# A change to a kernel

A Trainium2 kernel in raw Bass. Each change is traced through the code before it is run; then its result is given, and at the end why.

## The inputs

The reference program's inputs, by name, type and shape:

~~~text
x: float32 [8, 256, 1024]
itok_B_0_2: int32 [8]
condB_thresholds: float32 [8]
condB_deltas: float32 [8]
condB_zeropoints: float32 [8]
itok_B_3_7: int32 [8]
L0_cond_W: float32 [1024, 1024]
L0_cond_lora_A: float32 [5, 1024, 32]
L0_cond_lora_B_w: float32 [1024, 32]
L2_cond_weight: float32 [8, 1024, 1024]
L3_cond_A: float32 [8, 1024, 16]
L3_cond_B: float32 [8, 16, 1024]
~~~

## The kernel

This version passes the check below.

~~~python
from contextlib import ExitStack
import concourse.bass as bass
import numpy as np
from concourse import mybir
ALU = mybir.AluOpType
ACT = mybir.ActivationFunctionType
F32 = mybir.dt.float32
F32R = mybir.dt.float32r
F8 = mybir.dt.float8e5
I8 = mybir.dt.int8
I32 = mybir.dt.int32
P = 128
B, S, D = 8, 256, 1024
T = D // P
BW = T * S
HW = BW // 2
CW = BW // 4
HALF = T // 2
QUAD = 32
R0 = 32
R3 = 16
G = 8
TOP_LEVEL = 63.0
ROUND = 12582912.0
CANDS = 3
MASKS = 2
SLOTS = 2
CHUNKS = 3
STEEP = 2.0 ** 60
PARTS = (0, 4, 6, 8)
WARM = 14
LAST_ORDER = (0, 3, 1, 2)
UNITS = ((0, 0, HW), (0, HW, HW)) + tuple((b, 0, BW) for b in range(1, B - 1))\
    + tuple((B - 1, first * S, (end - first) * S) for first, end in zip(PARTS, PARTS[1:]))
LAST = len(UNITS) - len(PARTS) + 1
ORDER = (0, 2, 1, 3, 4, 6, 5, 7)
AHEAD = (21, 28, 36, 43, 50, 57, 64, 64)
ADDED = 2
def build(nc, x, labels, adapters, thresholds, deltas, zeropoints, w0, a0, b0, w2, b3, a3, out):
    with ExitStack() as ctx:
        def sb(name, shape, dt):
            return ctx.enter_context(nc.sbuf_tensor(name, shape, dt))
        def ps(name, shape):
            return ctx.enter_context(nc.psum_tensor(name, shape, F32))
        def sem(name):
            return ctx.enter_context(nc.semaphore(name))
        w0_hi = sb("w0_hi", [P, T, T * P], F32R)
        w0_lo = sb("w0_lo", [P, T, T * P], F32R)
        w2_sb = sb("w2_sb", [P, CHUNKS, 2, T * P], F32)
        x_raw = sb("x_raw", [P, BW], F32)
        x_hi = sb("x_hi", [P, 2, BW], F32R)
        x_lo = sb("x_lo", [P, 2, BW], F32R)
        x2 = sb("x2", [P, SLOTS, BW], F32)
        quant = sb("quant", [P, BW], F32)
        magnitude = sb("magnitude", [P, BW], F32)
        cand = sb("cand", [P, CANDS, BW], F32)
        mask = sb("mask", [P, MASKS, BW], F8)
        x3 = sb("x3", [P, BW], F32)
        a0_raw = sb("a0_raw", [P, T, R0], F32)
        b0_split = sb("b0_split", [P, D], F32R)
        low_split = sb("low_split", [P, 2, S], F32R)
        low_parts = sb("low_parts", [P, S], F32)
        b3_sb = sb("b3_sb", [P, T, 2 * QUAD], F32)
        bx_parts = sb("bx_parts", [P, S], F32)
        a3_raw = sb("a3_raw", [P, D], F32)
        a3_split = sb("a3_split", [P, D], F32R)
        bx_split = sb("bx_split", [P, S], F32R)
        ident = sb("ident", [P, P], F32)
        fold = sb("fold", [P, QUAD], F32)
        low_sum = sb("low_sum", [P, P], F32)
        bx_sum = sb("bx_sum", [P, P], F32)
        table_warmup = sb("table_warmup", [P, 1], F32)
        thr = sb("thr", [P, G], F32)
        delta = sb("delta", [P, G], F32)
        zp = sb("zp", [P, G], F32)
        sorted_thr = sb("sorted_thr", [P, G], F32)
        thr_bias = sb("thr_bias", [P, G], F32)
        inv_delta = sb("inv_delta", [P, G], F32)
        top = sb("top", [P, G], F32)
        lower = sb("lower", [P, G], F32)
        upper = sb("upper", [P, G], F32)
        not_bx_hi = sb("not_bx_hi", [P, 1], F32)
        not_a3_hi = sb("not_a3_hi", [P, 1], F32)
        label_ids = sb("label_ids", [1, B], I32)
        adapter_ids = sb("adapter_ids", [1, B], I32)
        l0_ps = ps("l0_ps", [P, 2, HW])
        l2_ps = ps("l2_ps", [P, 2, CW])
        l3_ps = ps("l3_ps", [P, CW])
        bx_ps = ps("bx_ps", [P, CW])
        ids_loaded = sem("ids_loaded")
        params_loaded = sem("params_loaded")
        b0_loaded = sem("b0_loaded")
        w0_loaded = [sem(f"w0_loaded{o}") for o in range(T)]
        x_loaded = [sem(f"x_loaded{h}") for h in range(2)]
        x_quarter_loaded = sem("x_quarter_loaded")
        w0_half_loaded = sem("w0_half_loaded")
        a0_loaded = sem("a0_loaded")
        w2_loaded = [sem(f"w2_loaded{q}") for q in range(4)]
        b3_loaded = sem("b3_loaded")
        a3_loaded = sem("a3_loaded")
        out_stored = [sem(f"out_stored{q}") for q in range(4)]
        ident_zeroed = sem("ident_zeroed")
        ident_ready = sem("ident_ready")
        sums_zeroed = sem("sums_zeroed")
        sums_ready = sem("sums_ready")
        fold_ready = sem("fold_ready")
        param_step = sem("param_step")
        marks_ready = sem("marks_ready")
        diag_added = sem("diag_added")
        w0_hi_done = sem("w0_hi_done")
        w0_split_done = sem("w0_split_done")
        b0_hi_done = sem("b0_hi_done")
        b0_split_done = sem("b0_split_done")
        x_hi_done = sem("x_hi_done")
        x_split_done = sem("x_split_done")
        x_neg_done = sem("x_neg_done")
        x_added = sem("x_added")
        low_done = sem("low_done")
        low_parts_done = sem("low_parts_done")
        low_sum_done = sem("low_sum_done")
        low_hi_done = sem("low_hi_done")
        low_split_done = sem("low_split_done")
        l0_done = sem("l0_done")
        x0_done = sem("x0_done")
        mag_done = sem("mag_done")
        rounded = sem("rounded")
        masked = sem("masked")
        scaled = sem("scaled")
        clipped = sem("clipped")
        merged = sem("merged")
        x2_done = sem("x2_done")
        l2_done = sem("l2_done")
        x3_done = sem("x3_done")
        a3_hi_done = sem("a3_hi_done")
        a3_split_done = sem("a3_split_done")
        bx_done = sem("bx_done")
        bx_parts_done = sem("bx_parts_done")
        bx_sum_done = sem("bx_sum_done")
        bx_hi_done = sem("bx_hi_done")
        bx_split_done = sem("bx_split_done")
        l3_done = sem("l3_done")
        out_done = sem("out_done")
        last_out_done = sem("last_out_done")
        def units_of(b):
            return [u for u, unit in enumerate(UNITS) if unit[0] == b]
        def x2_count(b):
            return units_of(b)[-1] + 1
        def x2_unit(u):
            b, first, n = UNITS[u]
            return x2[:, b % SLOTS, first:first + n]
        def l2_bank(b, q):
            if b == B - 1:
                return l0_ps[:, q // 2, (q % 2) * CW:(q % 2 + 1) * CW]
            return l2_ps[:, q % 2, :]
        def l3_bank(b, q):
            if b == B - 1:
                return l0_ps[:, q // 2, (q % 2) * CW:(q % 2 + 1) * CW]
            return (l3_ps[:, :], l2_ps[:, 0, :], l2_ps[:, 1, :], bx_ps[:, :])[q]
        def bx_whole(b):
            return bx_ps[:, S:2 * S] if b < B - 1 else bx_ps[:, 0:S]
        def w0_stage(n):
            return w2_sb[:, n // 2 % CHUNKS, n % 2, :]
        def w2_tile(b, o):
            if b == B - 1 and o >= T - 2:
                return x_raw[:, (o % 2) * T * P:(o % 2 + 1) * T * P]
            return w2_sb[:, (4 * b + o // 2) % CHUNKS, o % 2, :]
        def x0_halves(u):
            b, first, n = UNITS[u]
            return 2 * b + (first + n + HW - 1) // HW
        def x_pieces(b, h):
            return 2 * b + h + 2
        def w0_pieces(n):
            return n + 2
        block = ctx.enter_context(nc.Block())
        @block.sync
        def _(sp):
            def load_x(b):
                for h in range(2):
                    cols = slice(h * HW, (h + 1) * HW)
                    sp.dma_start(x_raw[:, cols], x[b, :, cols]).then_inc(x_loaded[h], 16)
            def load_a0(b):
                label = sp.value_load(label_ids[0:1, b:b + 1], min_val=0, max_val=a0.shape[0] - 1)
                sp.dma_start(a0_raw[:, :, :].rearrange("p k r -> p (k r)"),
                             a0[bass.ds(label, 1)].rearrange("l p w -> p (l w)")).then_inc(a0_loaded, 16)
            def load_w0(n):
                if n >= 2 * CHUNKS:
                    sp.wait_ge(w0_split_done, w0_pieces(n - 2 * CHUNKS))
                sp.dma_start(w0_stage(n), w0[ORDER[n]]).then_inc(w0_loaded[n], 16)
            def adapter_of(b):
                return sp.value_load(adapter_ids[0:1, b:b + 1], min_val=0, max_val=b3.shape[0] - 1)
            def load_w2(b, q, adapter):
                c = 4 * b + q
                if b == B - 1 and q == 3:
                    sp.wait_ge(x_added, 16 * (b - ADDED + 1))
                    sp.wait_ge(low_done, B)
                    dst = x_raw[:, :]
                else:
                    if c < CHUNKS:
                        sp.wait_ge(w0_split_done, w0_pieces((7, 3, 5)[q]))
                    else:
                        sp.wait_ge(l2_done, c - CHUNKS + 1)
                    dst = w2_sb[:, c % CHUNKS, :, :].rearrange("p o w -> p (o w)")
                sp.dma_start(dst, w2[bass.ds(adapter, 1), q].rearrange("l p o w -> p (l o) w")
                             .rearrange("p o w -> p (o w)")).then_inc(w2_loaded[q], 16)
            def load_adapter(b, adapter):
                if b == 0:
                    sp.wait_ge(b0_split_done, 1)
                else:
                    sp.wait_ge(bx_done, b)
                    sp.wait_ge(a3_split_done, b)
                sp.dma_start(b3_sb[:, :, :].rearrange("p k r -> p (k r)"),
                             b3[bass.ds(adapter, 1)].rearrange("l p w -> p (l w)")).then_inc(b3_loaded, 16)
                sp.dma_start(a3_raw[:, :], a3[bass.ds(adapter, 1)].rearrange("l r w -> r (l w)"))\
                  .then_inc(a3_loaded, 16)
            def load_batch(b):
                if b <= ADDED:
                    sp.wait_ge(x_split_done, x_pieces(b - 1, 1))
                else:
                    sp.wait_ge(x_added, 16 * (b - ADDED))
                sp.wait_ge(low_done, b)
                load_x(b)
                load_a0(b)
            def store(b, q):
                if b < B - 1:
                    sp.wait_ge(out_done, b * 4 + q + 1)
                elif q == 3:
                    sp.wait_ge(last_out_done, 1)
                else:
                    sp.wait_ge(out_done, b * 4 + q + 1)
                sp.dma_start(out[b, q], x3[:, q * CW:(q + 1) * CW]).then_inc(out_stored[q], 16)
            sp.dma_start(x_raw[:, 0:CW], x[0, :, 0:CW]).then_inc(x_quarter_loaded, 16)
            sp.dma_start(w0_stage(0)[:, 0:CW], w0[0, :, 0:CW]).then_inc(w0_half_loaded, 16)
            sp.dma_start(x_raw[:, CW:HW], x[0, :, CW:HW]).then_inc(x_loaded[0], 16)
            sp.dma_start(w0_stage(0)[:, CW:2 * CW], w0[0, :, CW:2 * CW]).then_inc(w0_loaded[0], 16)
            sp.dma_start(x_raw[:, HW:BW], x[0, :, HW:BW]).then_inc(x_loaded[1], 16)
            sp.dma_start(label_ids[:, :], labels.rearrange("(a n) -> a n", a=1)).then_inc(ids_loaded, 16)
            sp.dma_start(adapter_ids[:, :], adapters.rearrange("(a n) -> a n", a=1)).then_inc(ids_loaded, 16)
            for n in range(1, 5):
                load_w0(n)
            sp.wait_ge(ids_loaded, 2 * 16)
            load_a0(0)
            for q in range(4):
                sp.dma_start(a3_raw[q * QUAD:(q + 1) * QUAD, :], b0).then_inc(b0_loaded, 16)
            load_w0(5)
            for dst, src in ((thr, thresholds), (delta, deltas), (zp, zeropoints)):
                sp.dma_start(dst[:, :], src.rearrange("(a n) -> a n", a=1).to_broadcast([P, G]))\
                  .then_inc(params_loaded, 16)
            load_w0(6)
            load_w0(7)
            load_batch(1)
            adapter = adapter_of(0)
            for q in (1, 2, 0):
                load_w2(0, q, adapter)
            load_adapter(0, adapter)
            load_batch(2)
            load_batch(3)
            for s in range(1, B + 1):
                if s < B:
                    load_w2(s - 1, 3, adapter)
                if s < B:
                    adapter = adapter_of(s)
                    for q in range(3):
                        load_w2(s, q, adapter)
                        if q == 1 and s + 3 < B:
                            load_batch(s + 3)
                    if s == B - 1:
                        load_w2(s, 3, adapter)
                    load_adapter(s, adapter)
                for q in range(4) if s < B else LAST_ORDER:
                    store(s - 1, q)
            for q in range(4):
                sp.wait_ge(out_stored[q], 16 * B)
        @block.gpsimd
        def _(pool):
            pool.memset(ident[:, :], 0.0).then_inc(ident_zeroed, 1)
            pool.wait_ge(ident_zeroed, 1)
            pool.affine_select(out=ident[:, :], in_=ident[:, :], compare_op=ALU.not_equal, fill=1.0,
                               base=0, pattern=[[-1, P]], channel_multiplier=1).then_inc(ident_ready, 1)
            pool.memset(low_sum[:, :], 0.0).then_inc(sums_zeroed, 1)
            pool.memset(bx_sum[:, :], 0.0).then_inc(sums_zeroed, 1)
            pool.wait_ge(sums_zeroed, 2)
            pool.wait_ge(fold_ready, 1)
            pool.tensor_copy(low_sum[:, 0:2 * QUAD].rearrange("p (q r) -> p q r", q=2),
                             fold[:, :].unsqueeze(1).to_broadcast([P, 2, QUAD])).then_inc(sums_ready, 1)
            pool.tensor_copy(low_sum[:, 3 * QUAD:4 * QUAD], fold[:, :]).then_inc(sums_ready, 1)
            pool.tensor_copy(bx_sum[:, 0:3 * R3].rearrange("p (q r) -> p q r", q=3),
                             fold[:, 0:R3].unsqueeze(1).to_broadcast([P, 3, R3])).then_inc(sums_ready, 1)
            def add_x(b):
                pool.wait_ge(x_neg_done, 2 * (b - ADDED + 1))
                pool.dma_start(x_lo[:, b % 2, :], x_raw[:, :], accum_op=ALU.add).then_inc(x_added, 16)
            for b in range(ADDED, B):
                add_x(b)
        @block.scalar
        def _(act):
            def split_w0(n):
                act.wait_ge(diag_added, n + 1)
                act.activation(w0_hi[:, ORDER[n], :], w0_stage(n), ACT.Copy).then_inc(w0_hi_done, 1)
            def split_first_w0(h):
                cols = slice(h * CW, (h + 1) * CW)
                if h == 0:
                    act.wait_ge(diag_added, 1)
                else:
                    act.wait_ge(w0_loaded[0], 16)
                act.activation(w0_hi[:, 0, cols], w0_stage(0)[:, cols], ACT.Copy).then_inc(w0_hi_done, 1)
            def split_first_x(h):
                cols = slice(h * CW, (h + 1) * CW)
                act.wait_ge((x_quarter_loaded, x_loaded[0])[h], 16)
                act.activation(x_hi[:, 0, cols], x_raw[:, cols], ACT.Copy).then_inc(x_hi_done, 1)
            def split_x(b, h):
                cols = slice(h * HW, (h + 1) * HW)
                act.wait_ge(x_loaded[h], (b + 1) * 16)
                if b > 1:
                    act.wait_ge(l0_done, 2 * (b - 1))
                act.activation(x_hi[:, b % 2, cols], x_raw[:, cols], ACT.Copy).then_inc(x_hi_done, 1)
            def negate_x(b, h):
                cols = slice(h * HW, (h + 1) * HW)
                act.wait_ge(x_hi_done, x_pieces(b, h))
                act.activation(x_lo[:, b % 2, cols], x_hi[:, b % 2, cols].bitcast(F32), ACT.Copy, scale=-1.0)\
                   .then_inc(x_neg_done, 1)
            def split_batch(b):
                split_x(b, 0)
                split_x(b, 1)
                if b >= ADDED:
                    negate_x(b, 0)
                    negate_x(b, 1)
            def drain_low(b):
                act.wait_ge(low_done, b + 1)
                if b > 0:
                    act.wait_ge(low_sum_done, b)
                act.activation(low_parts[:, :], bx_ps[:, 0:S], ACT.Copy).then_inc(low_parts_done, 1)
            def low_rank_hi(b):
                act.wait_ge(low_sum_done, b + 1)
                if b > 1:
                    act.wait_ge(l0_done, 2 * (b - 1))
                act.activation(low_split[:, b % 2, :], bx_ps[:, S:2 * S], ACT.Copy).then_inc(low_hi_done, 1)
            def drain_l0(b, h):
                act.wait_ge(l0_done, 2 * b + h + 1)
                if b >= SLOTS:
                    act.wait_ge(x3_done, 4 * (b - SLOTS) + 4)
                act.activation(x2[:, b % SLOTS, h * HW:(h + 1) * HW], l0_ps[:, h, :], ACT.Copy).then_inc(x0_done, 1)
            def split_a3(b):
                act.wait_ge(a3_loaded, (b + 1) * 16)
                if b > 0:
                    act.wait_ge(l3_done, 4 * b)
                act.activation(a3_split[:, :], a3_raw[:, :], ACT.Copy).then_inc(a3_hi_done, 1)
            def drain_bx(b):
                act.wait_ge(bx_done, b + 1)
                if b > 0:
                    act.wait_ge(bx_sum_done, b)
                act.activation(bx_parts[:, :], bx_ps[:, 0:S], ACT.Copy).then_inc(bx_parts_done, 1)
            def split_bx(b):
                if b < B - 1:
                    act.wait_ge(bx_sum_done, b + 1)
                else:
                    act.wait_ge(bx_done, b + 1)
                if b > 0:
                    act.wait_ge(l3_done, 4 * b)
                act.activation(bx_split[:, :], bx_whole(b), ACT.Copy).then_inc(bx_hi_done, 1)
            def take_magnitude(u):
                b, first, n = UNITS[u]
                act.wait_ge(x0_done, x0_halves(u))
                if u > 0:
                    act.wait_ge(merged, (u - 1) * G + 1)
                    act.wait_ge(masked, u * (G - 1))
                act.activation(magnitude[:, 0:n], x2_unit(u), ACT.Abs).then_inc(mag_done, 1)
            def candidate(u, j):
                b, first, n = UNITS[u]
                c = u * G + j
                k = G - 1 - j
                if j == 0:
                    act.wait_ge(x0_done, x0_halves(u))
                if c >= CANDS:
                    act.wait_ge(merged, c - CANDS + 1)
                act.activation(cand[:, c % CANDS, 0:n], x2_unit(u), ACT.Identity, bias=ROUND,
                               scale=inv_delta[:, k:k + 1]).then_inc(rounded, 1)
            def test(u, j):
                n = UNITS[u][2]
                m = u * (G - 1) + j - 1
                k = G - 1 - j
                if m >= MASKS:
                    before, i = divmod(m - MASKS, G - 1)
                    act.wait_ge(merged, before * G + i + 2)
                act.activation(mask[:, m % MASKS, 0:n], magnitude[:, 0:n], ACT.Relu, bias=thr_bias[:, k:k + 1],
                               scale=STEEP, saturate=False).then_inc(masked, 1)
            def between(u, j):
                s = UNITS[u][0]
                if u == 0:
                    if j == 1:
                        split_batch(1)
                    if j == 3:
                        drain_l0(0, 1)
                        drain_low(1)
                    if j == 4:
                        low_rank_hi(1)
                    if j == 6:
                        split_batch(2)
                elif u == 1:
                    if j == 1:
                        drain_l0(1, 0)
                    if j == 4:
                        drain_l0(1, 1)
                        drain_low(2)
                    if j == 5:
                        low_rank_hi(2)
                elif s < B - 1:
                    if j == 1 and s + 2 < B:
                        split_batch(s + 2)
                    if j == 3:
                        split_a3(s - 1)
                        if s + 2 < B:
                            drain_low(s + 2)
                    if j == 4 and s + 2 < B:
                        low_rank_hi(s + 2)
                    if j == 7:
                        drain_bx(s - 1)
                        drain_l0(s + 1, 0)
                        split_bx(s - 1)
                        if s + 1 < B - 1:
                            drain_l0(s + 1, 1)
                elif u == LAST:
                    if j == 2:
                        split_a3(s - 1)
                    if j == 3:
                        drain_l0(s, 1)
                elif u == LAST + 2:
                    if j == 5:
                        drain_bx(s - 1)
                    if j == 6:
                        split_bx(s - 1)
            def quantise(u):
                candidate(u, 0)
                take_magnitude(u)
                candidate(u, 1)
                act.wait_ge(mag_done, u + 1)
                for j in range(1, G):
                    test(u, j)
                    if j + 1 < G:
                        candidate(u, j + 1)
                    between(u, j)
            act.wait_ge(ident_ready, 1)
            act.activation(table_warmup[:, :], ident[:, 0:1], ACT.Abs)
            for h in range(2):
                split_first_x(h)
                split_first_w0(h)
            split_x(0, 1)
            for n in range(1, 5):
                split_w0(n)
            drain_low(0)
            act.wait_ge(b0_loaded, 4 * 16)
            act.activation(b0_split[:, :], a3_raw[:, :], ACT.Copy, scale=0.5).then_inc(b0_hi_done, 1)
            split_w0(5)
            low_rank_hi(0)
            split_w0(6)
            split_w0(7)
            drain_l0(0, 0)
            act.wait_ge(param_step, 6)
            for u in range(len(UNITS)):
                quantise(u)
            split_a3(B - 1)
            split_bx(B - 1)
            act.wait_ge(l3_done, 4 * (B - 1) + LAST_ORDER.index(3) + 1)
            act.activation(x3[:, 3 * CW:4 * CW], l3_bank(B - 1, 3), ACT.Copy).then_inc(last_out_done, 1)
        @block.vector
        def _(dve):
            def add_diag(n):
                o = ORDER[n]
                if n == 0:
                    dve.wait_ge(w0_half_loaded, 16)
                else:
                    dve.wait_ge(w0_loaded[n], 16)
                d = w0_stage(n)[:, o * P:(o + 1) * P]
                dve.tensor_tensor(d, d, ident[:, :], ALU.add).then_inc(diag_added, 1)
            def split_w0(n):
                o = ORDER[n]
                dve.wait_ge(w0_hi_done, w0_pieces(n))
                dve.tensor_tensor(w0_lo[:, o, :], w0_stage(n), w0_hi[:, o, :].bitcast(F32),
                                  ALU.subtract).then_inc(w0_split_done, 1)
            def split_first_w0(h):
                cols = slice(h * CW, (h + 1) * CW)
                dve.wait_ge(w0_hi_done, h + 1)
                dve.tensor_tensor(w0_lo[:, 0, cols], w0_stage(0)[:, cols], w0_hi[:, 0, cols].bitcast(F32),
                                  ALU.subtract).then_inc(w0_split_done, 1)
            def split_first_x(h):
                cols = slice(h * CW, (h + 1) * CW)
                dve.wait_ge(x_hi_done, h + 1)
                dve.tensor_tensor(x_lo[:, 0, cols], x_raw[:, cols], x_hi[:, 0, cols].bitcast(F32),
                                  ALU.subtract).then_inc(x_split_done, 1)
            def split_x(b, h):
                cols = slice(h * HW, (h + 1) * HW)
                dve.wait_ge(x_hi_done, x_pieces(b, h))
                dve.tensor_tensor(x_lo[:, b % 2, cols], x_raw[:, cols], x_hi[:, b % 2, cols].bitcast(F32),
                                  ALU.subtract).then_inc(x_split_done, 1)
            def low_rank_lo(b):
                rows = slice(3 * QUAD, 4 * QUAD)
                dve.wait_ge(low_hi_done, b + 1)
                dve.tensor_tensor(low_split[rows, b % 2, :], bx_ps[rows, S:2 * S], low_split[rows, b % 2, :].bitcast(F32),
                                  ALU.subtract).then_inc(low_split_done, 1)
            def split_a3(b):
                dve.wait_ge(a3_hi_done, b + 1)
                dve.scalar_tensor_tensor(a3_split[:, :], a3_split[:, :].bitcast(F32), not_a3_hi[:, 0:1], a3_raw[:, :],
                                         ALU.mult, ALU.add).then_inc(a3_split_done, 1)
            def split_bx(b):
                dve.wait_ge(bx_hi_done, b + 1)
                dve.scalar_tensor_tensor(bx_split[:, :], bx_split[:, :].bitcast(F32), not_bx_hi[:, 0:1], bx_whole(b),
                                         ALU.mult, ALU.add).then_inc(bx_split_done, 1)
            def drain_l2(b, q):
                cols = slice(q * CW, (q + 1) * CW)
                if b > 0:
                    dve.wait_ge(out_stored[q], 16 * b)
                dve.wait_ge(l2_done, b * 4 + q + 1)
                dve.tensor_tensor(x3[:, cols], l2_bank(b, q), x2[:, b % SLOTS, cols], ALU.add).then_inc(x3_done, 1)
            def finish(b, q):
                cols = slice(q * CW, (q + 1) * CW)
                dve.wait_ge(l3_done, b * 4 + (q if b < B - 1 else LAST_ORDER.index(q)) + 1)
                dve.tensor_tensor(x3[:, cols], l3_bank(b, q), x3[:, cols], ALU.add).then_inc(out_done, 1)
            def scale(u, j):
                n = UNITS[u][2]
                c = u * G + j
                k = G - 1 - j
                t = cand[:, c % CANDS, 0:n]
                dve.wait_ge(rounded, c + 1)
                dve.tensor_scalar(t, t, -ROUND, delta[:, k:k + 1], ALU.add, ALU.mult).then_inc(scaled, 1)
            def clip(u, j):
                n = UNITS[u][2]
                c = u * G + j
                k = G - 1 - j
                t = cand[:, c % CANDS, 0:n]
                dve.wait_ge(scaled, c + 1)
                dve.tensor_scalar(t, t, lower[:, k:k + 1], upper[:, k:k + 1], ALU.max, ALU.min).then_inc(clipped, 1)
            def merge(u, j):
                n = UNITS[u][2]
                c = u * G + j
                y = quant[:, 0:n]
                t = cand[:, c % CANDS, 0:n]
                dve.wait_ge(clipped, c + 1)
                if j == 0:
                    dve.wait_ge(mag_done, u + 1)
                    if u > 0:
                        dve.wait_ge(x2_done, u)
                    dve.scalar_tensor_tensor(y, magnitude[:, 0:n], sorted_thr[:, G - 1:G], t, ALU.is_gt, ALU.mult)\
                        .then_inc(merged, 1)
                else:
                    m = u * (G - 1) + j - 1
                    dve.wait_ge(masked, m + 1)
                    dve.wait_ge(merged, c)
                    dve.copy_predicated(y, mask[:, m % MASKS, 0:n].bitcast(I8), t).then_inc(merged, 1)
            def between(u, j):
                s = UNITS[u][0]
                if u == 0:
                    if j == 1:
                        split_x(1, 0)
                        split_x(1, 1)
                    if j == 4:
                        low_rank_lo(1)
                elif u == 1:
                    if j == 5:
                        low_rank_lo(2)
                elif s < B - 1:
                    if j == 1:
                        drain_l2(s - 1, 0)
                    if j == 2:
                        drain_l2(s - 1, 1)
                    if j == 3:
                        split_a3(s - 1)
                    if j == 4:
                        drain_l2(s - 1, 2)
                        if s + 2 < B:
                            low_rank_lo(s + 2)
                    if j == 5:
                        drain_l2(s - 1, 3)
                    if j == 7:
                        split_bx(s - 1)
                elif u == LAST:
                    if j == 2:
                        split_a3(s - 1)
                    if j in (3, 5):
                        drain_l2(s - 1, j // 4)
                elif u == LAST + 1:
                    if j in (0, 3):
                        drain_l2(s - 1, 2 + j // 3)
                else:
                    if j == 7:
                        split_bx(s - 1)
            def quantise(u):
                scale(u, 0)
                clip(u, 0)
                for j in range(G):
                    if j + 1 < G:
                        scale(u, j + 1)
                    merge(u, j)
                    if j + 1 < G:
                        clip(u, j + 1)
                    between(u, j)
                dve.wait_ge(merged, (u + 1) * G)
                dve.tensor_tensor(x2_unit(u), x2_unit(u), quant[:, 0:UNITS[u][2]], ALU.add).then_inc(x2_done, 1)
                if 0 < UNITS[u][0] < B - 1:
                    for q in range(4):
                        finish(UNITS[u][0] - 1, q)
            dve.wait_ge(ident_ready, 1)
            for mark, low in ((not_bx_hi, slice(QUAD, 2 * QUAD)), (not_a3_hi, slice(R3, 2 * R3))):
                dve.tensor_reduce(mark[:, :], ident[:, :].rearrange("p (g c) -> p g c", g=2)[:, :, low],
                                  mybir.AxisListType.XY, ALU.add, negate=True).then_inc(marks_ready, 1)
            dve.tensor_reduce(fold[:, :], ident[:, :].rearrange("p (g r) -> p r g", g=4),
                              mybir.AxisListType.X, ALU.add).then_inc(fold_ready, 1)
            split_first_x(0)
            add_diag(0)
            split_first_w0(0)
            split_first_x(1)
            split_first_w0(1)
            add_diag(1)
            split_x(0, 1)
            add_diag(2)
            split_w0(1)
            add_diag(3)
            split_w0(2)
            add_diag(4)
            split_w0(3)
            split_w0(4)
            add_diag(5)
            rows = slice(QUAD, 2 * QUAD)
            dve.wait_ge(b0_hi_done, 1)
            dve.scalar_tensor_tensor(b0_split[rows, :], a3_raw[rows, :], 0.5,
                                     b0_split[rows, :].bitcast(F32), ALU.mult, ALU.subtract).then_inc(b0_split_done, 1)
            dve.wait_ge(params_loaded, 3 * 16)
            dve.max(sorted_thr[:, :], thr[:, :]).then_inc(param_step, 1)
            dve.reciprocal(inv_delta[:, :], delta[:, :]).then_inc(param_step, 1)
            dve.tensor_scalar(top[:, :], zp[:, :], -1.0, TOP_LEVEL, ALU.mult, ALU.add).then_inc(param_step, 1)
            dve.scalar_tensor_tensor(lower[:, :], zp[:, :], -1.0, delta[:, :], ALU.mult, ALU.mult)\
                .then_inc(param_step, 1)
            add_diag(6)
            split_w0(5)
            dve.wait_ge(param_step, 3)
            dve.tensor_tensor(upper[:, :], top[:, :], delta[:, :], ALU.mult).then_inc(param_step, 1)
            dve.tensor_scalar(thr_bias[:, :], sorted_thr[:, :], -STEEP, None, ALU.mult).then_inc(param_step, 1)
            low_rank_lo(0)
            add_diag(7)
            split_w0(6)
            split_w0(7)
            dve.wait_ge(param_step, 6)
            dve.wait_ge(marks_ready, 2)
            for u in range(len(UNITS)):
                quantise(u)
            b = B - 1
            for q in range(4):
                finish(b - 1, q)
            split_a3(b)
            for q in range(4):
                drain_l2(b, q)
            split_bx(b)
            for q in LAST_ORDER:
                if q != 3:
                    finish(b, q)
        @block.tensor
        def _(pe):
            def main0(b, o):
                h = o // HALF
                dst = l0_ps[:, h, (o % HALF) * S:(o % HALF + 1) * S]
                n = ORDER.index(o)
                if o == h * HALF and b > 0:
                    pe.wait_ge(x0_done, 2 * (b - 1) + h + 1)
                parts = ((0, 2), (2, 4), (4, 8)) if b == 0 and o == 0 else ((0, 4), (4, 8))
                for first, end in parts:
                    if b == 0 and o == 0:
                        pe.wait_ge(w0_hi_done, 1 if first < HALF else 2)
                        pe.wait_ge(x_split_done, (first + 2) // 2)
                    elif b == 0:
                        pe.wait_ge(w0_hi_done, w0_pieces(n))
                    elif o == 0 and b < ADDED:
                        pe.wait_ge(x_split_done, x_pieces(b, first // HALF))
                    elif o == 0:
                        pe.wait_ge(x_added, 16 * (b - ADDED + 1))
                    for w, v in ((w0_hi, x_hi), (w0_hi, x_lo), (w0_lo, x_hi)):
                        if b == 0 and w is w0_lo:
                            pe.wait_ge(w0_split_done, w0_pieces(n) if o > 0 or first == HALF else 1)
                        for k in range(first, end):
                            nc.tensor.matmul(dst, w[:, o, k * P:(k + 1) * P], v[:, b % 2, k * S:(k + 1) * S],
                                             start=(o % 2 == 0 and v is x_hi and w is w0_hi and k == 0), stop=False)
            def close0(b, o):
                h = o // HALF
                dst = l0_ps[:, h, (o % HALF) * S:(o % HALF + 1) * S]
                if o == 0:
                    pe.wait_ge(low_split_done, b + 1)
                    if b == 0:
                        pe.wait_ge(b0_split_done, 1)
                last = nc.tensor.matmul(dst, b0_split[:, o * P:(o + 1) * P], low_split[:, b % 2, :], start=False,
                                        stop=(o % 2 == 1))
                if o in (HALF - 1, T - 1):
                    last.then_inc(l0_done, 1)
            def low_rank0(b, after):
                for h in range(2):
                    pe.wait_ge(x_loaded[h], (b + 1) * 16)
                if b == 0:
                    pe.wait_ge(x_quarter_loaded, 16)
                pe.wait_ge(a0_loaded, (b + 1) * 16)
                if after > 0:
                    pe.wait_ge(out_done, 4 * after)
                for k in range(T):
                    rows = slice(k % 4 * QUAD, (k % 4 + 1) * QUAD)
                    last = nc.tensor.matmul(bx_ps[rows, 0:S], a0_raw[:, k, :], x_raw[:, k * S:(k + 1) * S],
                                            start=(k < 4), stop=(k >= 4))
                last.then_inc(low_done, 1)
            def sum_low(b):
                pe.wait_ge(sums_ready, 3)
                pe.wait_ge(low_parts_done, b + 1)
                nc.tensor.matmul(bx_ps[:, S:2 * S], low_sum[:, :], low_parts[:, :], start=True, stop=True)\
                  .then_inc(low_sum_done, 1)
            def tile0(n):
                b, i = divmod(n, T)
                o = ORDER[i]
                if i == 0 and 0 < b < 3:
                    low_rank0(b, 0)
                main0(b, o)
                if b > 2 or i >= HALF:
                    close0(b, o)
                else:
                    if b == 0 and i == 1:
                        low_rank0(b, 0)
                    if i == (2 if b == 0 else 1):
                        sum_low(b)
                    if i == HALF - 1:
                        for done in ORDER[:HALF]:
                            close0(b, done)
            def layer2(b, q):
                pe.wait_ge(w2_loaded[q], (b + 1) * 16)
                if q == 0:
                    pe.wait_ge(x2_done, x2_count(b))
                    if b > 0:
                        pe.wait_ge(out_done, 4 * b - 1)
                else:
                    if q > 1:
                        pe.wait_ge(x3_done, b * 4 + q - 1)
                for i in range(2):
                    o = 2 * q + i
                    for k in range(T):
                        last = nc.tensor.matmul(l2_bank(b, q)[:, i * S:(i + 1) * S], w2_tile(b, o)[:, k * P:(k + 1) * P],
                                                x2[:, b % SLOTS, k * S:(k + 1) * S], start=(k == 0), stop=(k == T - 1))
                last.then_inc(l2_done, 1)
            def last_layer2(part, quarters=range(4)):
                b = B - 1
                if part == 0:
                    pe.wait_ge(x0_done, 2 * B)
                pe.wait_ge(x2_done, LAST + part + 1)
                for q in quarters:
                    if part == 0:
                        pe.wait_ge(w2_loaded[q], (b + 1) * 16)
                    for i in range(2):
                        o = 2 * q + i
                        for k in range(PARTS[part], PARTS[part + 1]):
                            last = nc.tensor.matmul(l2_bank(b, q)[:, i * S:(i + 1) * S],
                                                    w2_tile(b, o)[:, k * P:(k + 1) * P],
                                                    x2[:, b % SLOTS, k * S:(k + 1) * S],
                                                    start=(i == 0 and k == 0), stop=(i == 1 and k == T - 1))
                    if part == len(PARTS) - 2:
                        last.then_inc(l2_done, 1)
            def low_rank3(b, q):
                if q == 0:
                    pe.wait_ge(b3_loaded, (b + 1) * 16)
                    pe.wait_ge(low_split_done, min(b + 4, B))
                    if b == B - 1:
                        pe.wait_ge(out_done, 4 * b)
                pe.wait_ge(x3_done, b * 4 + q + 1)
                n = 4 if b < B - 1 else 2
                w = P // n
                for k in (2 * q, 2 * q + 1):
                    rows = slice(k % n * w, (k % n + 1) * w)
                    last = nc.tensor.matmul(bx_ps[rows, 0:S], b3_sb[:, k, 0:w], x3[:, k * S:(k + 1) * S],
                                            start=(k < n), stop=(k >= T - n))
                if q == 3:
                    last.then_inc(bx_done, 1)
            def sum_bx(b):
                pe.wait_ge(bx_parts_done, b + 1)
                nc.tensor.matmul(bx_ps[:, S:2 * S], bx_sum[:, :], bx_parts[:, :], start=True, stop=True)\
                  .then_inc(bx_sum_done, 1)
            def layer3(b, q):
                if q == 0:
                    pe.wait_ge(bx_split_done, b + 1)
                    pe.wait_ge(a3_split_done, b + 1)
                on_x3 = b == B - 1 and q == 3
                for i in range(2):
                    o = 2 * q + i
                    last = nc.tensor.matmul(l3_bank(b, q)[:, i * S:(i + 1) * S], a3_split[:, o * P:(o + 1) * P],
                                            bx_split[:, :], start=not on_x3, stop=not on_x3 or i == 1)
                last.then_inc(l3_done, 1)
            pe.wait_ge(ident_ready, 1)
            for i in range(WARM):
                nc.tensor.matmul(l3_ps[:, 0:P], ident[:, :], ident[:, :], start=True, stop=True)
            for n in range(AHEAD[0]):
                tile0(n)
            for s in range(1, B - 1):
                for q in range(4):
                    if s + 2 < B:
                        if q == 2:
                            low_rank0(s + 2, s - 1)
                        if q == 3:
                            sum_low(s + 2)
                    layer2(s - 1, q)
                for i, n in enumerate(range(AHEAD[s - 1], AHEAD[s])):
                    tile0(n)
                    if i == 2:
                        for q in range(4):
                            low_rank3(s - 1, q)
                    if i == 3:
                        sum_bx(s - 1)
                    if i == 4:
                        for q in range(4):
                            layer3(s - 1, q)
            for q in range(4):
                layer2(B - 2, q)
            last_layer2(0)
            for q in range(4):
                low_rank3(B - 2, q)
            last_layer2(1, (0,))
            sum_bx(B - 2)
            last_layer2(1, (1, 2, 3))
            for q in range(4):
                layer3(B - 2, q)
            last_layer2(2)
            for q in range(4):
                low_rank3(B - 1, q)
            for i in range(2):
                nc.tensor.matmul(l3_bank(B - 1, 3)[:, i * S:(i + 1) * S], ident[:, :],
                                 x3[:, (T - 2 + i) * S:(T - 1 + i) * S], start=(i == 0), stop=False)
            for q in LAST_ORDER:
                layer3(B - 1, q)
def kernel(x, itok_B_0_2, condB_thresholds, condB_deltas, condB_zeropoints, itok_B_3_7, L0_cond_W,
           L0_cond_lora_A, L0_cond_lora_B_w, L2_cond_weight, L3_cond_A, L3_cond_B):
    import concourse.bacc as bacc
    from concourse.bass_utils import run_bass_kernel_spmd
    def tiles_of_weights(w):
        w = np.asarray(w)
        lead = w.shape[:-2]
        n = len(lead)
        w = w.reshape(*lead, T, P, T, P)
        return np.ascontiguousarray(w.transpose(*range(n), n, n + 3, n + 2, n + 1)).reshape(*lead, T, P, T * P)
    x = np.asarray(x)
    b3 = np.asarray(L3_cond_B).reshape(-1, R3, T, P).transpose(0, 3, 2, 1)
    b3 = np.concatenate([b3] * 3 + [np.zeros_like(b3)], axis=3)
    a3 = np.asarray(L3_cond_A).transpose(0, 2, 1)
    a3 = np.concatenate(([a3] * 3 + [np.zeros_like(a3)]) * 2, axis=1)
    arrays = {
        "x": x.reshape(B, S, T, P).transpose(0, 3, 2, 1).reshape(B, P, BW),
        "labels": np.asarray(itok_B_0_2),
        "adapters": np.asarray(itok_B_3_7),
        "thresholds": np.asarray(condB_thresholds),
        "deltas": np.asarray(condB_deltas),
        "zeropoints": np.asarray(condB_zeropoints),
        "w0": tiles_of_weights(L0_cond_W),
        "a0": np.asarray(L0_cond_lora_A).reshape(-1, T, P, R0).transpose(0, 2, 1, 3).reshape(-1, P, T * R0),
        "b0": np.asarray(L0_cond_lora_B_w).T,
        "w2": tiles_of_weights(L2_cond_weight).reshape(-1, 4, 2, P, T * P).transpose(0, 1, 3, 2, 4),
        "b3": b3.reshape(-1, P, T * 2 * QUAD),
        "a3": a3,
    }
    arrays = {name: np.ascontiguousarray(a) for name, a in arrays.items()}
    nc = bacc.Bacc("TRN2", target_bir_lowering=False, num_devices=1, dynamic_dma_scratch_size=1024)
    args = [nc.dram_tensor(name, a.shape, mybir.dt.from_np(a.dtype), kind="ExternalInput").ap()
            for name, a in arrays.items()]
    out = nc.dram_tensor("out", (B, 4, P, CW), F32, kind="ExternalOutput").ap()
    build(nc, *args, out)
    got = run_bass_kernel_spmd(nc, [arrays], core_ids=[0]).results[0]["out"]
    return np.ascontiguousarray(got.reshape(B, 4, P, 2, S).transpose(0, 4, 1, 3, 2)).reshape(B, S, D)
~~~

## The check

Each version is built for the chip and then run in the instruction-level simulator with its race detector on. The run must end, and the outputs must be finite and agree with the reference within bounds. A version can fail by a data race, a semaphore race, a deadlock, NaN or inf, wrong values, a read of memory that it has not written, or a refusal by the build. The simulator fills memory that was never written with NaN and refuses most reads of bytes that still belong to an earlier tile.

## Change 1, to the kernel above

~~~diff
--- before.py
+++ after.py
@@ -34,7 +34,7 @@
     + tuple((B - 1, first * S, (end - first) * S) for first, end in zip(PARTS, PARTS[1:]))
 LAST = len(UNITS) - len(PARTS) + 1
 ORDER = (0, 2, 1, 3, 4, 6, 5, 7)
-AHEAD = (21, 28, 36, 43, 50, 57, 64, 64)
+AHEAD = (22, 29, 36, 43, 50, 57, 64, 64)
 ADDED = 2
 def build(nc, x, labels, adapters, thresholds, deltas, zeropoints, w0, a0, b0, w2, b3, a3, out):
     with ExitStack() as ctx:
@@ -168,7 +168,7 @@
             b, first, n = UNITS[u]
             return 2 * b + (first + n + HW - 1) // HW
         def x_pieces(b, h):
-            return 2 * b + h + 2
+            return 2 * b + h + 3
         def w0_pieces(n):
             return n + 2
         block = ctx.enter_context(nc.Block())
@@ -283,8 +283,9 @@
             pool.tensor_copy(low_sum[:, 0:2 * QUAD].rearrange("p (q r) -> p q r", q=2),
                              fold[:, :].unsqueeze(1).to_broadcast([P, 2, QUAD])).then_inc(sums_ready, 1)
             pool.tensor_copy(low_sum[:, 3 * QUAD:4 * QUAD], fold[:, :]).then_inc(sums_ready, 1)
-            pool.tensor_copy(bx_sum[:, 0:3 * R3].rearrange("p (q r) -> p q r", q=3),
-                             fold[:, 0:R3].unsqueeze(1).to_broadcast([P, 3, R3])).then_inc(sums_ready, 1)
+            for half in range(2):
+                pool.tensor_copy(bx_sum[:, half * P // 2:half * P // 2 + 3 * R3].rearrange("p (q r) -> p q r", q=3),
+                                 fold[:, 0:R3].unsqueeze(1).to_broadcast([P, 3, R3])).then_inc(sums_ready, 1)
             def add_x(b):
                 pool.wait_ge(x_neg_done, 2 * (b - ADDED + 1))
                 pool.dma_start(x_lo[:, b % 2, :], x_raw[:, :], accum_op=ALU.add).then_inc(x_added, 16)
@@ -304,7 +305,7 @@
                 act.activation(w0_hi[:, 0, cols], w0_stage(0)[:, cols], ACT.Copy).then_inc(w0_hi_done, 1)
             def split_first_x(h):
                 cols = slice(h * CW, (h + 1) * CW)
-                act.wait_ge((x_quarter_loaded, x_loaded[0])[h], 16)
+                act.wait_ge((x_quarter_loaded, x_loaded[0], x_loaded[1], x_loaded[1])[h], 16)
                 act.activation(x_hi[:, 0, cols], x_raw[:, cols], ACT.Copy).then_inc(x_hi_done, 1)
             def split_x(b, h):
                 cols = slice(h * HW, (h + 1) * HW)
@@ -390,10 +391,14 @@
                     if j == 3:
                         drain_l0(0, 1)
                         drain_low(1)
-                    if j == 4:
+                    if j == 5:
+                        split_x(2, 0)
                         low_rank_hi(1)
                     if j == 6:
-                        split_batch(2)
+                        split_x(2, 1)
+                    if j == 7:
+                        negate_x(2, 0)
+                        negate_x(2, 1)
                 elif u == 1:
                     if j == 1:
                         drain_l0(1, 0)
@@ -442,12 +447,13 @@
             for h in range(2):
                 split_first_x(h)
                 split_first_w0(h)
-            split_x(0, 1)
+            split_first_x(2)
+            split_first_x(3)
             for n in range(1, 5):
                 split_w0(n)
-            drain_low(0)
             act.wait_ge(b0_loaded, 4 * 16)
             act.activation(b0_split[:, :], a3_raw[:, :], ACT.Copy, scale=0.5).then_inc(b0_hi_done, 1)
+            drain_low(0)
             split_w0(5)
             low_rank_hi(0)
             split_w0(6)
@@ -550,7 +556,7 @@
                     if j == 1:
                         split_x(1, 0)
                         split_x(1, 1)
-                    if j == 4:
+                    if j == 5:
                         low_rank_lo(1)
                 elif u == 1:
                     if j == 5:
@@ -607,8 +613,9 @@
             split_first_w0(0)
             split_first_x(1)
             split_first_w0(1)
+            split_first_x(2)
             add_diag(1)
-            split_x(0, 1)
+            split_first_x(3)
             add_diag(2)
             split_w0(1)
             add_diag(3)
@@ -658,7 +665,7 @@
                 n = ORDER.index(o)
                 if o == h * HALF and b > 0:
                     pe.wait_ge(x0_done, 2 * (b - 1) + h + 1)
-                parts = ((0, 2), (2, 4), (4, 8)) if b == 0 and o == 0 else ((0, 4), (4, 8))
+                parts = ((0, 2), (2, 4), (4, 6), (6, 8)) if b == 0 and o == 0 else ((0, 4), (4, 8))
                 for first, end in parts:
                     if b == 0 and o == 0:
                         pe.wait_ge(w0_hi_done, 1 if first < HALF else 2)
@@ -671,7 +678,7 @@
                         pe.wait_ge(x_added, 16 * (b - ADDED + 1))
                     for w, v in ((w0_hi, x_hi), (w0_hi, x_lo), (w0_lo, x_hi)):
                         if b == 0 and w is w0_lo:
-                            pe.wait_ge(w0_split_done, w0_pieces(n) if o > 0 or first == HALF else 1)
+                            pe.wait_ge(w0_split_done, w0_pieces(n) if o > 0 or first >= HALF else 1)
                         for k in range(first, end):
                             nc.tensor.matmul(dst, w[:, o, k * P:(k + 1) * P], v[:, b % 2, k * S:(k + 1) * S],
                                              start=(o % 2 == 0 and v is x_hi and w is w0_hi and k == 0), stop=False)
@@ -700,7 +707,7 @@
                                             start=(k < 4), stop=(k >= 4))
                 last.then_inc(low_done, 1)
             def sum_low(b):
-                pe.wait_ge(sums_ready, 3)
+                pe.wait_ge(sums_ready, 4)
                 pe.wait_ge(low_parts_done, b + 1)
                 nc.tensor.matmul(bx_ps[:, S:2 * S], low_sum[:, :], low_parts[:, :], start=True, stop=True)\
                   .then_inc(low_sum_done, 1)
@@ -781,6 +788,19 @@
                     last = nc.tensor.matmul(l3_bank(b, q)[:, i * S:(i + 1) * S], a3_split[:, o * P:(o + 1) * P],
                                             bx_split[:, :], start=not on_x3, stop=not on_x3 or i == 1)
                 last.then_inc(l3_done, 1)
+            def layer3_pair(b, q):
+                if q == 0:
+                    pe.wait_ge(bx_split_done, b + 1)
+                    pe.wait_ge(a3_split_done, b + 1)
+                for i in range(2):
+                    for side in range(2):
+                        o = 2 * (q + side) + i
+                        rows = slice(side * P // 2, (side + 1) * P // 2)
+                        last = nc.tensor.matmul(l3_bank(b, q + side)[:, i * S:(i + 1) * S],
+                                                a3_split[rows, o * P:(o + 1) * P], bx_split[rows, :],
+                                                start=True, stop=True)
+                        if i == 1:
+                            last.then_inc(l3_done, 1)
             pe.wait_ge(ident_ready, 1)
             for i in range(WARM):
                 nc.tensor.matmul(l3_ps[:, 0:P], ident[:, :], ident[:, :], start=True, stop=True)
@@ -802,8 +822,8 @@
                     if i == 3:
                         sum_bx(s - 1)
                     if i == 4:
-                        for q in range(4):
-                            layer3(s - 1, q)
+                        layer3_pair(s - 1, 0)
+                        layer3_pair(s - 1, 2)
             for q in range(4):
                 layer2(B - 2, q)
             last_layer2(0)
@@ -812,8 +832,8 @@
             last_layer2(1, (0,))
             sum_bx(B - 2)
             last_layer2(1, (1, 2, 3))
-            for q in range(4):
-                layer3(B - 2, q)
+            layer3_pair(B - 2, 0)
+            layer3_pair(B - 2, 2)
             last_layer2(2)
             for q in range(4):
                 low_rank3(B - 1, q)
~~~

### Trace

1. The diff, in order:
 - `AHEAD` becomes (22, 29, 36, ...), moving the PE tile boundaries around the first two s trips.
 - `x_pieces` gains one (`x_hi_done`, `x_split_done`).
 - GpSimd fills `bx_sum` in two halves; `sums_ready` now reaches 4.
 - ACT `split_first_x` accepts h = 2, 3.
 - ACT `between` for u = 0: `split_x(2, 0)` and `low_rank_hi(1)` at j=5, `split_x(2, 1)` at j=6, negations at j=7.
 - ACT start: two quarter splits replace `split_x(0, 1)`, and `drain_low(0)` comes after the b0 activation.
 - DVE: `low_rank_lo(1)` at j=5, quarter splits around `add_diag(1)`.
 - PE `main0`: four parts for the first tile; `w0_lo` waits on `first >= HALF`.
 - `sum_low` waits for 4.
 - `layer3_pair` is new and replaces `layer3` for batches 0 to B-2; it uses partitions 0:64 and 64:128 of `a3_split` and `bx_split`.

2. Quarter counts. Batch 0 now raises `x_hi_done` four times and batch 1 twice, so batch b, half h is number 4+2(b-1)+h+1 = 2b+h+3. This gives 5 and 6 for batch 1, 7 and 8 for batch 2. `x_split_done` is 4 after batch 0 and 6 after batch 1; `load_batch(1)` waits for `x_pieces(0, 1)` = 4, `load_batch(2)` for 6. The PE parts with first = 0, 2, 4, 6 wait `(first + 2) // 2` = 1, 2, 3, 4. Quarter h has CW = 512 columns, k = 2h and 2h+1. The counts agree.

3. `w0_lo` for the first tile: columns 0:CW hold k = 0..3 at P columns each. Parts 0 and 2 need count 1, parts 4 and 6 need `w0_pieces(0)` = 2. Closed.

4. ACT and DVE start. Can the reorder block? ACT needs `diag_added` 1 for its first w0 piece, then issues quarters 2 and 3 with only `x_loaded[1]` = 16. DVE's `split_first_x(2)` needs `x_hi_done` 3, which ACT raises before it asks for `diag_added` 2. The b0 activation needs only its loads; `drain_low(0)` then needs `low_done` 1, from PE after tile 1. DVE's `add_diag(5)` precedes its wait for `b0_hi_done`. No cycle there.

5. `sums_ready`: one increment for `low_sum[:, 0:64]`, one for 96:128, two for `bx_sum`, so 4. The columns are 0:48 and 64:112, since `half * P // 2` is 0 or 64. The zeroing is waited on through `sums_zeroed` 2.

6. `layer3_pair` values. `bx_sum` makes rows 0..47 and 64..111 both hold three copies of the sum. `not_bx_hi` is -1 where p % 64 is in 32..63, `not_a3_hi` where p % 64 is in 16..31, and the host repeats a3 over both 64-row halves. Each half therefore yields hi*hi + hi*lo + lo*hi. The two sides write different banks (`l3_ps` with `l2_ps` 0, then `l2_ps` 1 with `bx_ps`). The Trainium skill's PSUM page names as a hazard different row tiles writing one bank; no bank is shared inside a pair. `l3_done` rises in q order, because matmuls complete in program order by the skill's TensorE page.

7. ACT's j=5 work: `split_x(2, 0)` waits `x_loaded[0]` 48 and `l0_done` 2. The load is issued after `x_split_done` 6 (DVE, u=0, j=1) and `low_done` 2 (PE, tile 8). Both come earlier. `low_rank_hi(1)` then needs `low_sum_done` 2 from tile 9. DVE's `low_rank_lo(1)` moves to j=5 to match. Closed.

8. `AHEAD`. The prologue runs tiles 0..21. Tile 20 is b=2, i=4, o=4 and waits `x0_done` 4, given by `drain_l0(1, 1)` at u=1, as before. Tile 21 is b=2, i=5, o=6, with no `x0_done` wait. Then s=1 runs `layer2(0, q)` and `range(22, 29)`: i=0 is n=22, i=1 is n=23, i=2 is n=24. `tile0(n)` is called before `if i == 2:` issues `low_rank3`. Tile 24 is divmod(24, 8) = (3, 0), so o=0, h=0, and `pe.wait_ge(x0_done, 2 * (b - 1) + h + 1)` waits for 5. Who raises the fifth?

9. `x0_done` increments on ACT: `drain_l0(0, 0)` before the units gives 1; u=0, j=3 gives 2; u=1, j=1 and j=4 give 3 and 4. The fifth is `drain_l0(2, 0)` at u=2 (s=1), j=7. The lines there are `drain_bx(s - 1)` and only then `drain_l0(s + 1, 0)`. `drain_bx(0)` begins with `act.wait_ge(bx_done, b + 1)`, so it waits for 1.

10. `bx_done` is incremented only at the end of `low_rank3(b, 3)`. For b=0 that call sits on PE after `tile0(24)` has been issued. So PE waits on `x0_done` 5 before `low_rank3(0, ...)`, while ACT waits on `bx_done` 1 before `drain_l0(2, 0)`. Could another path supply either count? `x0_done` is raised only in `drain_l0`, and both queues wait in program order. No path exists.

11. The old numbers for comparison: `range(21, 28)` gives i=2 as n=23, so `low_rank3(0, ...)` came before tile 24 at i=3, and `drain_bx(0)` could proceed. The shift by one tile puts batch 3's first tile in front. The second trip (29..35) and later trips are never reached.

12. Weighing: counts, weights of the sums and bank choices of the new pair hold. The cycle between PE at tile 24 and ACT at `drain_bx(0)` is independent of timing, with no race or bad value found before it. The forecast is a run that stops without finishing.

Verdict before the run: it deadlocks (chance of passing: 3 in 100).

### Result

The version deadlocked.

~~~text
DeadlockException: Deadlock detected!
simulate(): machine quiescent with 15 timeline(s) still parked — deadlock:
  Core 0: PE waits for ACT, ACT waits for PE.
  Core 0: PE is stuck at I-3103 (EventSemaphore, just before kernel.py:683): x0_done (Sem148) is 4 and must be >= 5. ACT I-864 (Activation, kernel.py:341) would add 1, but comes 2 instructions after I-861, where ACT is stuck; 11 more instructions would add to it.
~~~

## Trying a fix

Step 10 found this cycle. PE parks at `x0_done` 4, needing 5, and ACT parks before `drain_l0(2, 0)`. A repair must issue `low_rank3(0, ...)` before tile 24; moving it to `i == 1` for `s == 1` keeps the new `AHEAD`.

~~~diff
--- before.py
+++ after.py
@@ -817,5 +817,5 @@
                 for i, n in enumerate(range(AHEAD[s - 1], AHEAD[s])):
                     tile0(n)
-                    if i == 2:
+                    if i == (1 if s == 1 else 2):
                         for q in range(4):
                             low_rank3(s - 1, q)
~~~

At `s == 1`, `low_rank3(0, ...)` follows tile 23, so `bx_done` reaches 1 before tile 24 asks for `x0_done` 5. Its own `x3_done` and `low_split_done` waits are served by unit 2 at j=4 and j=5. At `s == 2`, tile 32 follows `low_rank3(1, ...)`. Tile 28 follows `sum_bx(0)`, which frees `split_bx(0)` and `drain_l0(2, 1)`. The remaining risk is a fault in `layer3_pair`, never reached so far; its banks and counts look sound. Chance of passing: 90 in 100.

The patched version passed the check.

The run confirms that the cycle is gone and that `layer3_pair`, now reached, passes in the simulator; the patched version was not run on a chip. The patch cures the fault and keeps change 1 whole. It gives up having tile 24 ahead of `low_rank3(0, ...)`. "A repair must issue `low_rank3(0, ...)` before tile 24" is false: ACT's j=7 block could instead put `drain_l0(s + 1, 0)` before `drain_bx(s - 1)`.

## Why change 1 failed

The deciding rule comes from the code: each queue meets its waits in order, and neither count has another source. In the starting kernel `AHEAD[0]` = 21 protected these lines, because i=2 was tile 23. A chip would hang too (not run). The Trainium skill's page "Debugging Trainium Hangs" lists unsatisfiable semaphore waits as a cause.

The trace in hindsight. Steps 8 to 10 decided it, and they hold. The message confirms the mutual wait of PE and ACT, and step 11 rightly names what the old 21 protected.

The recount agrees with these counts of the trace too: `x_pieces` gives 5 and 6 for batch 1 and 7 and 8 for batch 2, `sums_ready` reaches 4, and tile 20 waits for 4.

The doubts about the quarter splits, `bx_sum` and `layer3_pair` were not settled by the deadlock itself. The patched version keeps those edits and passed, which supports closing them for the simulator only. No second fault showed.

To carry over. When a change shifts how many tiles one queue issues before a fixed point in its loop, recompute which tile now stands ahead of each increment there. Check whether that tile's wait is fed by another engine's instruction queued behind a wait for that same increment.
